# Layer-1 ScalarE schedule: where the sparse tile outputs are issued among the weight, sum-scaling and sign work, and how many are issued per chunk

A Trainium2 kernel in raw Bass, reviewed for correctness before it was run.

## The reference

~~~python
import numpy as np
import jax
import jax.numpy as jnp
def _softmax(x, axis=-1):
    return jax.nn.softmax(x, axis=axis)
def _gelu(x):
    return jax.nn.gelu(x, approximate=True)
def _silu(x):
    return jax.nn.silu(x)
def _sigmoid(x):
    return jax.nn.sigmoid(x)
def _layernorm(x, axis=-1, eps=1e-5):
    m = jnp.mean(x, axis=axis, keepdims=True)
    v = jnp.var(x, axis=axis, keepdims=True)
    return (x - m) / jnp.sqrt(v + eps)
def _scatter_add(tgt, idx, src, axis=0):
    return tgt.at[idx].add(src)
def _segment_sum(src, seg, n):
    return jax.ops.segment_sum(src, seg, n)
kernel_name = 'mk_adj_preln_d2_adj_256_02dfce'
def setup_inputs(seed: int = 0):
    np.random.seed(seed)
    _w = jnp.asarray
    def _rec_inputs():
        import jax
        import jax.numpy as jnp
        _gk = jax.random.key(seed)
        x = -0.000929 + 1 * jax.random.normal(jax.random.fold_in(_gk, 1), (8192, 256), jnp.float32)
        _a = jax.random.bernoulli(jax.random.fold_in(_gk, 2), 0.000488281, (8192, 8192))
        _a = jnp.logical_or(_a, jnp.swapaxes(_a, -1, -2))
        _a = jnp.logical_or(_a, jnp.eye(8192, dtype=bool))
        adj = _a.astype(jnp.int32)
        return x, adj
    x, adj = _rec_inputs()
    def _L0_gnn_setup():
        import jax, jax.numpy as jnp
        import numpy as np
        NEG_INF = -1000000000.0
        LEAKY_SLOPE = 0.2
        key = jax.random.key(seed)
        k1, k2, k3, k4 = jax.random.split(key, 4)
        N, F_IN, F_OUT = (4096, 256, 256)
        h = jax.random.normal(k1, (N, F_IN), dtype=jnp.float32)
        adj = jax.random.randint(k2, (N, N), 0, 2, dtype=jnp.int32)
        W = jax.random.normal(k3, (F_IN, F_OUT), dtype=jnp.float32) / np.sqrt(F_IN)
        a = jax.random.normal(k4, (2 * F_OUT,), dtype=jnp.float32) / np.sqrt(2 * F_OUT)
        return {'h': h, 'adj': adj, 'W': W, 'a': a}
    _L0_gnn_all = _L0_gnn_setup()
    _L0_gnn_in = {k: v for k, v in _L0_gnn_all.items() if k in ('W', 'a', )}
    del _L0_gnn_all
    def _L1_gnn_setup():
        import jax, jax.numpy as jnp
        import numpy as np
        N, D = (8192, 256)
        NEG_BIG = -9000000000000000.0
        key = jax.random.key(seed)
        k1, k2, k3 = jax.random.split(key, 3)
        h = jax.random.normal(k1, (N, D), dtype=jnp.float32)
        adj = jax.random.randint(k2, (N, N), 0, 2, dtype=jnp.int32)
        bound = np.sqrt(6.0 / (2 * D + 1)).astype(np.float32)
        a = jax.random.uniform(k3, (2 * D, 1), dtype=jnp.float32, minval=-bound, maxval=bound)
        return {'h': h, 'adj': adj, 'a': a}
    _L1_gnn_all = _L1_gnn_setup()
    _L1_gnn_in = {k: v for k, v in _L1_gnn_all.items() if k in ('a', )}
    del _L1_gnn_all
    return {
        "x": x,
        "adj": adj,
        "L0_gnn_W": _L0_gnn_in["W"],
        "L0_gnn_a": _L0_gnn_in["a"],
        "L1_gnn_a": _L1_gnn_in["a"],
    }
def reference(x, adj, L0_gnn_W, L0_gnn_a, L1_gnn_a):
    import jax
    import jax.numpy as jnp
    def _L0_gnn_ref(h, adj, W, a):
        import jax, jax.numpy as jnp
        import numpy as np
        NEG_INF = -1000000000.0
        LEAKY_SLOPE = 0.2
        Wh = h @ W
        F_OUT = Wh.shape[1]
        e_left = Wh @ a[:F_OUT]
        e_right = Wh @ a[F_OUT:]
        e = e_left[:, None] + e_right[None, :]
        e = jnp.where(adj == 0, jnp.float32(NEG_INF), e)
        attention = jax.nn.softmax(e, axis=1)
        h_prime = attention @ Wh
        return jax.nn.leaky_relu(h_prime, negative_slope=LEAKY_SLOPE)
    def _L1_gnn_ref(h, adj, a):
        import jax, jax.numpy as jnp
        import numpy as np
        N, D = (8192, 256)
        NEG_BIG = -9000000000000000.0
        d = h.shape[1]
        h1 = h @ a[:d]
        h2 = h @ a[d:]
        e = jax.nn.leaky_relu(h1 + h2.T, negative_slope=0.01)
        attention = jnp.where(adj > 0, e, NEG_BIG)
        attention = jax.nn.softmax(attention, axis=1)
        return attention @ h
    h = jnp.maximum(_layernorm(x, axis=-1), 0.0)
    x = x + _L0_gnn_ref(h, adj, L0_gnn_W, L0_gnn_a)
    h = jnp.maximum(_layernorm(x, axis=-1), 0.0)
    x = x + _L1_gnn_ref(h, adj, L1_gnn_a)
    return x
_drawn_inputs = setup_inputs
def setup_inputs(seed=0):
    import zlib
    import numpy as np
    out = dict(_drawn_inputs(seed))
    spreads = {}
    factors = {}
    for name, (base, spread) in spreads.items():
        noise = np.random.default_rng([zlib.crc32(name.encode()), seed]).standard_normal(out[name].shape)
        drawn = base * np.exp(spread * noise) if base else spread * noise
        out[name] = jnp.asarray(drawn.astype(out[name].dtype))
    for name, factor in factors.items():
        out[name] = (out[name] * factor).astype(out[name].dtype)
    return out
~~~

## The kernel before

This version deadlocked:

~~~text
DeadlockException: Deadlock detected!
simulate(): machine quiescent with 27 timeline(s) still parked — deadlock:
  core 0 I-10926: parked on SemWait { wait: SyncWait { sync_type: semaphore, id: 214, ant_name: Some("fac_ready"), wait_mode: sem_ge_imm, wait_value: Some(2), wait_reg: None }, receive_overhead_ns: 8 }
  core 0 I-10927: parked on DeviceAcquire { device: Engine { engine: Activation, component: WAIT_STAGE }, role: OTHER, parts: DeviceParts { mask: 65535, mode: 0 } }
  core 0 I-10928: parked on DeviceAcquire { device: Engine { engine: Activation, component: WAIT_STAGE }, role: OTHER, parts: DeviceParts { mask: 65535, mode: 0 } }
  core 0 I-10929: parked on DeviceAcquire { device: Engine { engine: Activation, component: WAIT_STAGE }, role: OTHER, parts: DeviceParts { mask: 65535, mode: 0 } }
  core 0 I-10931: parked on DeviceAcquire { device: Engine { engine: Activation, component: WAIT_STAGE }, role: OTHER, parts: DeviceParts { mask: 65535, mode: 0 } }
  core 0 I-10932: parked on DeviceAcquire { device: Engine { engine: Activation, component: WAIT_STAGE }, role: OTHER, parts: DeviceParts { mask: 65535, mode: 0 } }
  core 0 I-10934: parked on DeviceAcquire { device: Engine { engine: Activation, component: WAIT_STAGE }, role: OTHER, parts: DeviceParts { mask: 65535, mode: 0 } }
  core 0 I-10935: parked on DeviceAcquire { device: Engine { engine: Activation, component: WAIT_STAGE }, role: OTHER, parts: DeviceParts { mask: 65535, mode: 0 } }
[cut]
~~~

Parts that the change does not touch are left out, as marked.

~~~python
import concourse.bass as bass
from concourse import mybir
from contextlib import ExitStack
import math
EDGE = 0.000488281
MOST = 24
ND = 20
def slot_counts(n, tiles, rows):
    p = 2 * EDGE - EDGE * EDGE
    chance = [math.exp(math.lgamma(n) - math.lgamma(k + 1) - math.lgamma(n - k) + k * math.log(p)
                       + (n - 1 - k) * math.log(1 - p)) for k in range(MOST)]
    counts = []
    for m in range(tiles):
        c = 1
        while c < MOST:
            above = max(0.0, 1.0 - math.fsum(chance[:c]))
            r = tiles * rows
            if r * above + 4 * math.sqrt(r * above * (1 - above)) + 1 <= rows * m:
                break
            c += 1
        counts.append(c)
    return counts
def two_layer_graph_attention(nc, x, adj, w0, a0, a1, pack_w, key_w, key_pos, ident, tri, caps, row_ids, out):
    f32, f16 = mybir.dt.float32, mybir.dt.float16
    bf16, u16, i32 = mybir.dt.bfloat16, mybir.dt.uint16, mybir.dt.int32
    ALU = mybir.AluOpType
    ACT = mybir.ActivationFunctionType
    AX = mybir.AxisListType
    RMAX = bass.bass_isa.ReduceOp.max
    P = 128
    N, D = x.shape
    T = N // P
    EPS = 1e-5
    SLOPE0 = 0.2
    SLOPE1 = 0.01
    VS = 2048.0
    BITS = 16
    WPB = P // BITS
    ROW = D + 2
    DV = D + 1
    Q = 4
    QC = N // Q
    QB = QC // P
    XC = 8
    XB = 4
    LAG = 6
    UN = 4
    VU = 16
    NPK = 4
    PKL = 3
    NX = 4
    SP0 = ND
    NS = T - SP0
    assert NS % UN == 0 and UN == NX == NPK
    KW = 16
    KPB = P // KW
    NK = N // KW
    HK = NK // 2
    HT = 16
    KT = 2 * HT
    SLOTS = MOST
    DEG, OWN, H1S = SLOTS, SLOTS + 1, SLOTS + 2
    REC = SLOTS + 3
    KC = 20
    KC0 = 3
    NOTHING = -1e30
    SORT = NS + UN
    ROUNDS = 3
    pk_d = nc.dram_tensor("packed_adj", (T, P, T * WPB), u16).ap()
    x1_d = nc.dram_tensor("x_after_layer0", (T, P, D), f32).ap()
    h_d = nc.dram_tensor("h_of_layer1", (N + 1, ROW), f32).ap()
    rec_d = nc.dram_tensor("sorted_lists", (NS * P, REC), i32).ap()
    h1_d = nc.dram_tensor("h1_row", (T, P), f32).ap()
# ... lines 74 to 77 left out
    with outer:
        banks = outer.enter_context(nc.psum_tensor("banks", [P, 8, 512], f32))
        bank = [banks[:, i, :] for i in range(8)]
        h1all = outer.enter_context(nc.sbuf_tensor("h1all", [P, T], f32))
        h2all = outer.enter_context(nc.sbuf_tensor("h2all", [P, T], f32))
        rec = outer.enter_context(nc.sbuf_tensor("rec", [P, NS, REC], i32))
        rec_f = rec[:, :, :].bitcast(f32)
        capv = outer.enter_context(nc.sbuf_tensor("capv", [P, NS], f32))
        cnt = outer.enter_context(nc.sbuf_tensor("cnt", [P, NS], f32))
        full = outer.enter_context(nc.sbuf_tensor("full", [P, 4], f32))
        idf = outer.enter_context(nc.sbuf_tensor("idf", [P, P], f32))
        ctx = ExitStack()
        with ctx:
            def sb(name, shape, dt):
                return ctx.enter_context(nc.sbuf_tensor(name, shape, dt))
            def sem(name):
                return ctx.enter_context(nc.semaphore(name))
            SH = 4
            HV = sb("HV", [P, T + SH, ROW], f32)
            H = HV[:, SH:T + SH, :]
# ... lines 98 to 229 left out
            SPARSE, DENSE = SP0, -NS
            def stored(n):
                return 32 * min(n, NS // NX) + 16 * max(0, n - NS // NX)
            def offset(t):
                return SPARSE if t < NS else DENSE
            @block.sync
            def _(sp):
# ... lines 237 to 426 left out
            def _(dve):
# ... lines 428 to 503 left out
                def finish(t, b, n_in, reuse, kept, off):
                    dve.wait_ge(ysb_ready, t + 1)
                    nc.vector.scalar_tensor_tensor(lr[:, :], ysb[:, :], SLOPE0, ysb[:, :], ALU.mult,
                                                   ALU.max).then_inc(lr_ready, 1)
                    dve.wait_ge(lr_ready, t + 1)
                    dve.wait_ge(xt_in[b], n_in)
# ... lines 510 to 535 left out
                def extract(t, j, b):
# ... lines 537 to 539 left out
                    for h in range(2):
                        nc.vector.max(ktop[:, j, h * HT:h * HT + 8], keys[:, h * HK:(h + 1) * HK])\
                            .then_inc(top_ready, 1)
                    dve.wait_ge(top_ready, t * 6 + 2)
# ... lines 544 to 550 left out
                    for h in range(2):
                        nc.vector.max(ktop[:, j, h * HT + 8:h * HT + 16], kraw[:, h * HK:(h + 1) * HK])\
                            .then_inc(top_ready, 1)
                    dve.wait_ge(top_ready, t * 6 + 6)
                    nc.vector.memset(fence[:, 0:1], 0.0).then_inc(keys_used, 1)
                BITS_OPS = 10 + 5 * ROUNDS
                PER = BITS_OPS + 1
# ... lines 558 to 588 left out
                def decode_list(e, j):
                    nc.vector.memset(fence[:, 1:2], 0.0)
                    words = kc[:, j, :, :]
                    for i in range(SLOTS // 8):
                        top = c24[:, j, 8 * i:8 * i + 8]
                        nc.vector.max(top, words).then_inc(c24_ready, 1)
                        if i < SLOTS // 8 - 1:
                            dve.wait_ge(c24_ready, (e * UN + j) * 5 + 2 * i + 1)
# ... lines 597 to 600 left out
                def decode_end(e):
                    dve.wait_ge(c24_ready, (e * UN + UN) * 5)
                    nc.vector.tensor_copy(rec[:, bass.ds(e * UN, UN), 0:SLOTS], c24[:, :, :])
                    nc.vector.tensor_copy(cnt[:, bass.ds(e * UN, UN)], cnt8[:, :])
                    nc.vector.tensor_tensor(full[:, :], full[:, :], fl[:, :], ALU.max)\
                        .then_inc(dec_ready, 1)
                    dve.wait_ge(dec_ready, e * PER + PER)
# ... lines 608 to 624 left out
                def counts(t):
                    return (16 * ((t + 1) // NPK) or None, 16 * ((t - 1) // NX + 1),
                            stored((t - 1) // NX) or None, 3 * (t - 1) or None, offset(t - 2))
                def body(k, off, lists):
# ... lines 629 to 634 left out
                SCAN = [1 << i for i in range((NS - 1).bit_length())]
# ... lines 636 to 660 left out
                def sort_ranks():
                    at = KC + 4 + 2 * len(SCAN)
                    dve.wait_ge(rank_ps, 1)
                    nc.vector.tensor_copy(pbs[:, :], kps[0][:, 0:KC]).then_inc(sort_ready, 1)
                    dve.wait_ge(sort_ready, at + 1)
                    for i in range(KC):
                        nc.vector.scalar_tensor_tensor(prod[:, i, :], scana[:, i, :], pbs[:, i:i + 1],
                                                       member[:, i, :], ALU.add, ALU.mult)\
                            .then_inc(sort_ready, 1)
                    dve.wait_ge(sort_ready, at + 1 + KC)
                    nc.vector.reduce_sum(rsum[:, :], prod.rearrange("p k m -> p m k"), AX.X)\
                        .then_inc(sort_ready, 1)
                    dve.wait_ge(sort_ready, at + 2 + KC)
                    nc.vector.tensor_copy(rec_f[:, :, DEG], cnt[:, :])
                    nc.vector.tensor_copy(rec[:, :, OWN], own[:, :])
# ... lines 676 to 721 left out
                    pe.wait_ge(h_ready, t + 1)
                    if t >= 2:
                        pe.wait_ge(hT_ready, t - 1)
                    for c in range(2):
                        last = nc.tensor.transpose(tps[t % 2][:, c * P:(c + 1) * P],
                                                   H[:, t, c * P:(c + 1) * P], idf[:, :])
                    last.then_inc(tr_ready, 1)
                def project(t):
                    pe.wait_ge(hT_ready, t + 1)
                    if t >= 3:
                        pe.wait_ge(wh_ready, t - 2)
                    for c in range(2):
                        nc.tensor.matmul(wps[t % 3][:, 0:D], hT[:, t % 2, c, :], w_sb[:, c, :],
                                         start=(c == 0), stop=(c == 1))
                    for c in range(2):
                        last = nc.tensor.matmul(rps[:, t:t + 1], hT[:, t % 2, c, :], ucol[:, c:c + 1],
                                                start=(c == 0), stop=(c == 1))
                    last.then_inc(proj_ready, 1)
                def aggregate(t, b, v0_wait=False, reuse=True, half_way=None):
                    pe.wait_ge(adjT_ready, t + 1)
                    if reuse:
                        pe.wait_ge(ysb_ready, t - 1)
                    for jb in range(T):
                        if v0_wait:
                            pe.wait_ge(v0_ready, jb + 1)
                        for s in range(2):
                            last = nc.tensor.matmul(acc[b][:, 0:DV], adjT_h[:, b, jb, :],
                                                    V0[:, jb, s, 0:DV], start=(jb == 0 and s == 0),
                                                    stop=(jb == T - 1 and s == 1))
                        if half_way and jb == T // 2:
                            half_way()
                    last.then_inc(acc_ready, 1)
                for t in range(T):
                    transpose_h(t)
                    if t >= 1:
                        project(t - 1)
                project(T - 1)
                pack(0, 0, True)
                pe.wait_ge(wh_ready, T)
                pe.wait_ge(ones_set, 3)
                keys(0, 0, False)
                pack(1, 1, True)
                aggregate(0, 0, v0_wait=True, reuse=False)
                aggregate(1, 1, reuse=False, half_way=lambda: (pack(2, 0, False), keys(1, 1, False)))
                with pe.Fori(1, NS // 2) as k:
                    for b in range(2):
                        pack(k * 2 + b + 1, (b + 1) % 2, False)
                        keys(k * 2 + b, b)
                        aggregate(k * 2 + b, b)
                with pe.Fori(NS // 2, SORT // 2) as k:
                    for b in range(2):
                        pack(k * 2 + b + 1, (b + 1) % 2, False)
                        aggregate(k * 2 + b, b)
                for b in range(2):
                    pack(SORT + b + 1, (b + 1) % 2, False)
                    aggregate(SORT + b, b)
                pe.wait_ge(totals_ready, 1)
                nc.tensor.matmul(kps[0][:, 0:KC], trib[:, 0:P], sums2[:, 1, :], start=True, stop=False)
                nc.tensor.matmul(kps[0][:, 0:KC], trib[:, P:2 * P], sums2[:, 0, :], start=False, stop=True)\
                    .then_inc(rank_ps, 1)
                with pe.Fori(SORT // 2 + 1, T // 2 - 1) as k:
                    for b in range(2):
                        pack(k * 2 + b + 1, (b + 1) % 2, False)
                        aggregate(k * 2 + b, b)
                pack(T - 1, 1, False)
                aggregate(T - 2, 0)
                aggregate(T - 1, 1)
        G = 4
        NG = T // G
        NGD = SP0 // G
        GC = G * P
        CB = 4
        NC = T // CB
        C = NGD * NC
        HS = 4
        UB = 2
        NU = NC // UB
        HB = CB // 2
        RB = 4
        BIG = 2.0 ** 100
        BS = 6
        NBUF = 4
        LEAD = 3
        FIRST = 1.35
        OUT_LAG = 5
        slots = slot_counts(N, NS, P)
        batch = []
        for m in range(NS):
            parts = -(-slots[m] // BS)
            for i in range(parts):
                batch.append((m, slots[m] * i // parts, slots[m] * (i + 1) // parts))
        row = [(m, s, k) for k, (m, s0, s1) in enumerate(batch) for s in range(s0, s1)]
        begin = [row.index((m, s0, k)) for k, (m, s0, s1) in enumerate(batch)]
        at = [sum(slots[:m]) for m in range(NS + 1)]
        last = [max(k for k in range(len(batch)) if batch[k][0] == m) for m in range(NS)]
        fills = [sum(batch[i][2] - batch[i][1] for i in range(k % NBUF, k + 1, NBUF)) for k in range(len(batch))]
        pace = [FIRST * min(n, NC) + max(0, n - NC) for n in range(C)]
        rows_by = [len(row) * a // pace[-1] for a in pace]
        rows_by = [0] + [int(a) for a in rows_by]
        def lead_of(q):
            return sum(1 for b in begin if b < q + LEAD) if q < len(row) else len(batch)
        def ended(q):
            if q == len(row):
                return NS
            return sum(1 for m in range(NS - 1) if q > at[m + 1] + 3)
        ctx = ExitStack()
        with ctx:
            def sb(name, shape, dt):
                return ctx.enter_context(nc.sbuf_tensor(name, shape, dt))
            def sem(name):
                return ctx.enter_context(nc.semaphore(name))
            Vp = sb("Vp", [P, T, 2, ROW], f16)
            Vn = sb("Vn", [P, T, 2, ROW], f16)
            adjp = sb("adjp", [P, 2, UB * CB, GC], u16)
            adjp_h = adjp[:, :, :, :].bitcast(f16)
            adjn = sb("adjn", [P, 2, CB, GC], u16)
            adjn_h = adjn[:, :, :, :].bitcast(f16)
            adjn_b = adjn[:, :, :, :].bitcast(bf16)
            pkg = sb("pkg", [P, 2, G, T // 2 * WPB], u16)
            h1bc = sb("h1bc", [P, 2, GC], f32)
            hs = sb("hs", [P, HS, ROW], f32)
            x1g = sb("x1g", [P, G, D], f32)
            evn = hs[:, :, 0:D]
            early = x1g[:, :, :].rearrange("p g n -> p (g n)")
            E, sM, dM = [early[:, i * 2 * T:(i + 1) * 2 * T].rearrange("p (s t) -> p s t", s=2)
                         for i in range(3)]
            tM = early[:, 6 * T:7 * T]
            h1T = early[0:T, 7 * T:7 * T + P]
            sS = early[:, 9 * T:9 * T + 2 * NS].rearrange("p (s t) -> p s t", s=2)
            tS = early[:, 11 * T:11 * T + NS]
            exc = early[:, 12 * T:12 * T + NS]
            gat = sb("gat", [P, NBUF, BS, ROW], f32)
            sacc = sb("sacc", [P, 2, 2, DV], f32)
            sout = sb("sout", [P, 2, D], f32)
            e8 = sb("e8", [P, 2, 2, BS], f32)
            w8 = sb("w8", [P, 2, BS], f32)
            hb = sb("hb", [P, 2, NS], f32)
            srd = sb("srd", [P, 2], f32)
            M1 = sb("M1", [P, 4], f32)
            red_in = sb("red_in", [P, 3], f32)
            red = sb("red", [P, 3], f32)
            flag = sb("flag", [P, 1], f32)
            redi = sb("redi", [P, 1], i32)
            Es = sb("Es", [P, 2, T], f32)
            nh2 = sb("nh2", [P, T], f32)
            ab = idf[:, :].rearrange("p (s t) -> p s t", s=2)
            den2 = cnt[:, 0:2 * G].rearrange("p (s g) -> p s g", s=2)
            den = cnt[:, 2 * G:3 * G]
            rd = cnt[:, 3 * G:4 * G]
            fac = cnt[:, 4 * G:6 * G].rearrange("p (s g) -> p s g", s=2)
            h_in = [sem(f"h_in{i}") for i in range(HS)]
            pkg_in = [sem(f"pkg_in{i}") for i in range(2)]
            h1bc_in = [sem(f"h1bc_in{i}") for i in range(2)]
            x1g_in = sem("x1g_in")
            h1T_ps = sem("h1T_ps")
            h1T_sb = sem("h1T_sb")
            h1_out = sem("h1_out")
            exc_ready = sem("exc_ready")
            mx_ready = sem("mx_ready")
            M_all = sem("M_all")
            flag_ready = sem("flag_ready")
            redi_ready = sem("redi_ready")
            nh2_ready = sem("nh2_ready")
            negM_ready = sem("negM_ready")
            E_ready = sem("E_ready")
            Es_ready = sem("Es_ready")
            sM_ready = sem("sM_ready")
            s01_ready = sem("s01_ready")
            tM_ready = sem("tM_ready")
            dM_ready = sem("dM_ready")
            sS_ready = sem("sS_ready")
            ab_ready = sem("ab_ready")
            vhi1_ready = sem("vhi1_ready")
            v_ready = sem("v_ready")
            sign_ready = sem("sign_ready")
            bits_ready = sem("bits_ready")
            pos_ready = sem("pos_ready")
            neg_ready = sem("neg_ready")
            unit_used = sem("unit_used")
            pos_taken = sem("pos_taken")
            evn_ready = sem("evn_ready")
            den2_ready = sem("den2_ready")
            den_ready = sem("den_ready")
            rd_ready = sem("rd_ready")
            fac_ready = sem("fac_ready")
            o_ready = sem("o_ready")
            o_out = sem("o_out")
            gat_in = [sem(f"gat_in{i}") for i in range(NBUF)]
            e8_ready = sem("e8_ready")
            w8_ready = sem("w8_ready")
            hb_ready = sem("hb_ready")
            sacc_ready = sem("sacc_ready")
            row_added = sem("row_added")
            srd_ready = sem("srd_ready")
            so_ready = sem("so_ready")
            so_out = [sem(f"so_out{i}") for i in range(2)]
            block = ctx.enter_context(nc.Block())
            @block.sync
            def _(sp):
                def load_words(g, half):
                    at = half * (T // 2 * WPB)
                    sp.dma_start(pkg[:, half, :, :],
                                 pk_d[bass.ds(g * G, G), :, at:at + T // 2 * WPB]
                                 .rearrange("g p n -> p g n")).then_inc(pkg_in[half], 16)
                def load_h1(g, b):
                    sp.dma_start(h1bc[:, b, :], h1_d[bass.ds(g * G, G), :]
                                 .rearrange("g p -> (g p)").rearrange("(o n) -> o n", o=1)
                                 .partition_broadcast(P)).then_inc(h1bc_in[b], 16)
                for b in range(HS):
                    sp.dma_start(hs[:, b, :], h_d[b * P + 1:(b + 1) * P + 1, :]).then_inc(h_in[b], 16)
                load_words(0, 0)
# ... lines 933 to 959 left out
                        sp.wait_ge(bits_ready, g * NU + NU)
                        load_words(g + 1, 1)
                    if h1s:
                        sp.wait_ge(sign_ready, (g * NC + NC) * 2)
                        load_h1(g + 2, b)
                for g in range(NGD):
                    group(g, g % 2, g < NGD - 1, g < NGD - 2, g == 0)
                store_out(NGD - 1)
                sp.wait_ge(o_out, NGD * 16)
                for b in range(2):
                    sp.wait_ge(so_out[b], NS // 2 * 16)
                with sp.If(sp.value_load(redi[0:1, 0:1]) > 0):
                    load_words(NGD, 0)
                    load_words(NGD, 1)
                    load_h1(NGD, NGD % 2)
                    load_h1(NGD + 1, (NGD + 1) % 2)
                    even = NGD + 2 + NGD % 2
                    for g in range(NGD, even):
                        group(g, g % 2, True, True, g == NGD)
                    with sp.Fori(even // 2, NG // 2 - 1) as k:
                        for b in range(2):
                            group(k * 2 + b, b, True, True, False)
                    group(NG - 2, 0, True, False, False)
                    group(NG - 1, 1, False, False, False)
                    store_out(NG - 1)
                    sp.wait_ge(o_out, NG * 16)
            @block.gpsimd
            def _(pool):
                pool.wait_ge(mx_ready, 1)
                nc.gpsimd.partition_all_reduce(red[:, :], red_in[:, :], P, RMAX).then_inc(M_all, 1)
                def scatter(m):
                    pool.wait_ge(so_ready, m + 1)
                    pool.indirect_dma_start(
                        out, bass.IndirectOffsetOnAxis(ap=rec[:, m, OWN:OWN + 1], axis=0),
                        sout[:, m % 2, :], None, compute_op=ALU.add).then_inc(so_out[m % 2], 16)
                done = 0
                for k, (m, s0, s1) in enumerate(batch):
                    if k >= NBUF:
                        pool.wait_ge(row_added, begin[k - NBUF + 1])
                    for s in range(s0, s1):
                        pool.indirect_dma_start(
                            gat[:, k % NBUF, s - s0, :], None, h_d,
                            bass.IndirectOffsetOnAxis(ap=rec[:, m, s:s + 1], axis=0))\
                            .then_inc(gat_in[k % NBUF], 16)
                    while done < NS and last[done] + OUT_LAG <= k:
                        scatter(done)
                        done += 1
                for m in range(done, NS):
                    scatter(m)
            @block.scalar
            def _(act):
                act.wait_ge(negM_ready, 2)
                nc.scalar.activation(E[:, 0, :], h2all[:, :], ACT.Exp, bias=M1[:, 2:3])\
                    .then_inc(E_ready, 1)
                nc.scalar.activation(E[:, 1, :], h2all[:, :], ACT.Exp, scale=SLOPE1, bias=M1[:, 3:4])\
                    .then_inc(E_ready, 1)
                act.wait_ge(dM_ready, 2)
                act.wait_ge(h1T_ps, 1)
                nc.scalar.activation(ab[:, :, :], dM[:, :, :], ACT.Exp).then_inc(ab_ready, 1)
                act.wait_ge(Es_ready, 1)
                def high_halves(t, j, n_in):
                    act.wait_ge(h_in[j], n_in)
                    for s, V in ((0, Vp), (1, Vn)):
                        nc.scalar.activation(V[:, t, 0, :], hs[:, j, :], ACT.Copy,
                                             scale=Es[:, s, t:t + 1]).then_inc(vhi1_ready, 1)
                def signs(u, n, g2, c, h, reuse):
                    if reuse:
                        act.wait_ge(unit_used, u - RB + 1)
                    for jb in range(h * HB, (h + 1) * HB):
                        j = c * CB + jb
                        i = nc.scalar.activation(adjn_b[:, c % 2, jb, :], h1bc[:, g2, :], ACT.Relu,
                                                 scale=-BIG, bias=nh2[:, j:j + 1])
                    i.then_inc(sign_ready, 1)
                def scale_sums(g, first):
                    act.wait_ge(fac_ready, g * 2 + 2)
                    if not first:
                        act.wait_ge(o_ready, g * G)
                    for i in range(G):
                        nc.scalar.activation(evn[:, i, :], bank[2 * i + 1][:, 0:D], ACT.Copy,
                                             scale=fac[:, 1, i:i + 1]).then_inc(evn_ready, 1)
                def weights(k):
                    m, s0, s1 = batch[k]
                    act.wait_ge(gat_in[k % NBUF], 16 * fills[k])
                    if k >= 2:
                        act.wait_ge(w8_ready, k - 1)
                    for i, scale in ((0, 1.0), (1, SLOPE1)):
                        nc.scalar.activation(e8[:, k % 2, i, 0:s1 - s0], gat[:, k % NBUF, 0:s1 - s0, DV],
                                             ACT.Exp, scale=scale, bias=hb[:, i, m:m + 1]).then_inc(e8_ready, 1)
                def tile_out(m):
                    act.wait_ge(srd_ready, m + 1)
                    if m >= 2:
                        act.wait_ge(so_out[m % 2], m // 2 * 16)
                    nc.scalar.activation(sout[:, m % 2, :], sacc[:, m % 2, 0, 0:D], ACT.Copy,
                                         scale=srd[:, m % 2:m % 2 + 1]).then_inc(so_ready, 1)
                act.wait_ge(nh2_ready, 1)
                act.wait_ge(h1bc_in[0], 16)
                act.wait_ge(hb_ready, 2)
                for h in range(2):
                    signs(h, 0, 0, 0, h, False)
                weighed = out_done = 0
                for n in range(C):
                    g, c = n // NC, n % NC
                    if g == 0:
                        for j in range(CB):
                            high_halves(c * CB + j, j % HS, (c * CB + j) // HS * 16 + 16)
                    for k in range(weighed, lead_of(rows_by[n + 1])):
                        weights(k)
                        weighed = k + 1
                    if g > 0 and c == 0:
                        scale_sums(g - 1, g == 1)
                    if n + 1 < C:
                        g1, c1 = (n + 1) // NC, (n + 1) % NC
                        if c1 == 0:
                            act.wait_ge(h1bc_in[g1 % 2], 16 * (g1 // 2 + 1))
                        for h in range(2):
                            signs(2 * n + 2 + h, n + 1, g1 % 2, c1, h, 2 * n + 2 + h >= RB)
                    for m in range(out_done, ended(rows_by[n])):
                        tile_out(m)
                        out_done = m + 1
                for m in range(out_done, NS):
                    tile_out(m)
                scale_sums(NGD - 1, NGD == 1)
                with act.If(act.value_load(redi[0:1, 0:1]) > 0):
                    def dense(g, g2, n_in, tail):
                        act.wait_ge(h1bc_in[g2], n_in)
                        for c in range(NC):
                            for h in range(2):
                                signs((g * NC + c) * 2 + h, g * NC + c, g2, c, h, True)
                            if c == 0 and tail:
                                scale_sums(g - 1, False)
                    even = NGD + 1 + (NGD + 1) % 2
                    for g in range(NGD, even):
                        dense(g, g % 2, 16 * (g // 2 + 1), g > NGD)
                    with act.Fori(even // 2, NG // 2) as k:
                        for b in range(2):
                            dense(k * 2 + b, b, k * 16 + 16, True)
                    scale_sums(NG - 1, False)
            @block.vector
            def _(dve):
                nc.vector.tensor_tensor(exc, rec_f[:, :, DEG], capv[:, :], ALU.subtract).then_inc(exc_ready, 1)
                nc.vector.reduce_max(red_in[:, 0:1], h2all[:, :], AX.X)
                nc.vector.reduce_max(red_in[:, 1:2], full[:, :], AX.X)
                dve.wait_ge(exc_ready, 1)
                nc.vector.reduce_max(red_in[:, 2:3], exc, AX.X).then_inc(mx_ready, 1)
                dve.wait_ge(h1T_ps, 1)
                nc.vector.tensor_copy(h1T[:, :], bank[7][0:T, 0:P]).then_inc(h1T_sb, 1)
                nc.vector.tensor_scalar(nh2[:, :], h2all[:, :], -BIG, None, ALU.mult)\
                    .then_inc(nh2_ready, 1)
                dve.wait_ge(M_all, 1)
                Mh = red[:, 0:1]
                nc.vector.tensor_scalar(M1[:, 2:3], Mh, -1.0, None, ALU.mult).then_inc(negM_ready, 1)
                nc.vector.tensor_scalar(M1[:, 3:4], Mh, -SLOPE1, None, ALU.mult)\
                    .then_inc(negM_ready, 1)
                nc.vector.tensor_tensor(flag[:, :], red[:, 1:2], red[:, 2:3], ALU.max).then_inc(flag_ready, 1)
                nc.vector.tensor_scalar(sM[:, 0, :], h1all[:, :], Mh, None, ALU.add)\
                    .then_inc(sM_ready, 1)
                nc.vector.tensor_scalar(sS[:, 0, :], rec_f[:, :, H1S], Mh, None, ALU.add)\
                    .then_inc(sS_ready, 1)
                dve.wait_ge(flag_ready, 1)
                nc.vector.tensor_scalar(redi[:, :], flag[:, :], 0.0, None, ALU.is_gt).then_inc(redi_ready, 1)
                dve.wait_ge(sM_ready, 1)
                nc.vector.tensor_scalar(sM[:, 1, :], sM[:, 0, :], SLOPE1, None, ALU.mult)\
                    .then_inc(s01_ready, 1)
                dve.wait_ge(sS_ready, 1)
                nc.vector.tensor_scalar(sS[:, 1, :], sS[:, 0, :], SLOPE1, None, ALU.mult)\
                    .then_inc(sS_ready, 1)
                dve.wait_ge(s01_ready, 1)
                nc.vector.tensor_tensor(tM[:, :], sM[:, 0, :], sM[:, 1, :], ALU.max).then_inc(tM_ready, 1)
                dve.wait_ge(sS_ready, 2)
                nc.vector.tensor_tensor(tS, sS[:, 0, :], sS[:, 1, :], ALU.max).then_inc(sS_ready, 1)
                dve.wait_ge(tM_ready, 1)
                for s in range(2):
                    nc.vector.tensor_tensor(dM[:, s, :], sM[:, s, :], tM[:, :], ALU.subtract)\
                        .then_inc(dM_ready, 1)
                dve.wait_ge(sS_ready, 3)
                for s in range(2):
                    nc.vector.tensor_tensor(sS[:, s, :], sS[:, s, :], tS, ALU.subtract).then_inc(sS_ready, 1)
                dve.wait_ge(E_ready, 2)
                nc.vector.tensor_scalar(Es[:, :, :], E[:, :, :], VS, None, ALU.mult).then_inc(Es_ready, 1)
                dve.wait_ge(sS_ready, 5)
                dve.wait_ge(negM_ready, 2)
                for s in range(2):
                    nc.vector.tensor_scalar(hb[:, s, :], sS[:, s, :], M1[:, 2 + s:3 + s], None, ALU.add)\
                        .then_inc(hb_ready, 1)
                dve.wait_ge(Es_ready, 1)
                def low_halves(t, j):
                    for s, V in ((0, Vp), (1, Vn)):
                        dve.wait_ge(vhi1_ready, 2 * t + s + 1)
                        nc.vector.scalar_tensor_tensor(V[:, t, 1, :], hs[:, j, :],
                                                       Es[:, s, t:t + 1], V[:, t, 0, :],
                                                       ALU.mult, ALU.subtract).then_inc(v_ready, 1)
                def unpack(n, g, c, reuse):
                    if c % (NC // 2) == 0:
                        dve.wait_ge(pkg_in[c // (NC // 2)], g * 16 + 16)
                    if reuse:
                        dve.wait_ge(unit_used, (n - UB) * 2)
                    words = pkg[:, c // (NC // 2), :, :].rearrange("p g (t w) -> p t g w", w=WPB)
                    for k in range(BITS):
                        dst = adjp[:, c // UB % 2, :, :].rearrange("p t (g i) -> p t g i", g=G)\
                            [:, :, :, k * WPB:(k + 1) * WPB]
                        src = words[:, c % (NC // 2) * CB:(c % (NC // 2) + UB) * CB, :, :]
                        if k <= 14:
                            i = nc.vector.tensor_scalar(dst, src, 1 << k, 14 - k, ALU.bitwise_and,
                                                        ALU.logical_shift_left)
                        else:
                            i = nc.vector.tensor_scalar(dst, src, 1 << k, k - 14, ALU.bitwise_and,
                                                        ALU.logical_shift_right)
                    i.then_inc(bits_ready, 1)
                def masks(c):
                    at = c % UB * CB
                    return (adjp[:, c // UB % 2, at:at + CB, :].rearrange("p t i -> p (t i)"),
                            adjn[:, c % 2, :, :].rearrange("p t i -> p (t i)"))
                def negatives(n, g, c):
                    both, part = masks(c)
                    if c % UB == 0:
                        dve.wait_ge(bits_ready, g * NU + c // UB + 1)
                    dve.wait_ge(sign_ready, n * 2 + 2)
                    nc.vector.tensor_tensor(part, both, part, ALU.bitwise_and).then_inc(neg_ready, 1)
                def positives(n, c):
                    both, part = masks(c)
                    dve.wait_ge(neg_ready, n + 1)
                    nc.vector.tensor_tensor(both, both, part, ALU.bitwise_xor).then_inc(pos_ready, 1)
                def take_sums(g):
                    dve.wait_ge(unit_used, (g * NC + NC) * 2)
# ... lines 1184 to 1207 left out
                def larger(k):
# ... lines 1209 to 1212 left out
                    nc.vector.tensor_tensor(w8[:, k % 2, 0:b], e8[:, k % 2, 0, 0:b], e8[:, k % 2, 1, 0:b],
                                            ALU.max).then_inc(w8_ready, 1)
                def add_row(q):
                    m, s, k = row[q]
# ... lines 1217 to 1230 left out
                def join(m):
                    dve.wait_ge(row_added, at[m + 1])
                    nc.vector.tensor_tensor(sacc[:, m % 2, 0, :], sacc[:, m % 2, 0, :], sacc[:, m % 2, 1, :],
                                            ALU.add).then_inc(sacc_ready, 1)
# ... lines 1235 to 1252 left out
                for n in range(C):
                    g, c = n // NC, n % NC
                    q0, q1 = rows_by[n], rows_by[n + 1]
                    cuts = (min(q0 + 1, q1), min(q0 + 3, q1))
                    if c % UB == 0:
# ... lines 1258 to 1322 left out
_INS = ['x', 'adj', 'L0_gnn_W', 'L0_gnn_a', 'L1_gnn_a']
def kernel(**inputs):
# ... lines 1325 to 1330 left out
    def add(name, a):
        arrays[name] = a
        args.append(nc.dram_tensor(name, a.shape, _mybir.dt.from_np(a.dtype), kind="ExternalInput").ap())
# ... lines 1334 to 1348 left out
    out = nc.dram_tensor("out", inputs["x"].shape, _mybir.dt.float32, kind="ExternalOutput").ap()
    two_layer_graph_attention(nc, *args, out)
    r = run(nc, [arrays], core_ids=[0])
    return r.results[0]["out"]
~~~

## The change

The second layer runs dense groups and gathered sparse tiles together, and ScalarE serves both from one in-order stream. The change moves the finished sparse tiles' `tile_out` to the front of each chunk. It adds `awaited(q)`, which counts the tile outputs VectorE needs before it can add rows up to `q`, and issues those before `scale_sums`. VectorE should then never stop on a `sacc` slot whose release sits behind a ScalarE wait on VectorE itself.

~~~diff
--- before.py
+++ after.py
@@ -823,8 +823,10 @@
         def ended(q):
             if q == len(row):
                 return NS
             return sum(1 for m in range(NS - 1) if q > at[m + 1] + 3)
+        def awaited(q):
+            return max(0, sum(1 for m in range(NS) if at[m] < q) - 2)
         ctx = ExitStack()
         with ctx:
             def sb(name, shape, dt):
                 return ctx.enter_context(nc.sbuf_tensor(name, shape, dt))
@@ -1061,22 +1063,25 @@
                     g, c = n // NC, n % NC
                     if g == 0:
                         for j in range(CB):
                             high_halves(c * CB + j, j % HS, (c * CB + j) // HS * 16 + 16)
+                    for m in range(out_done, ended(rows_by[n])):
+                        tile_out(m)
+                        out_done = m + 1
                     for k in range(weighed, lead_of(rows_by[n + 1])):
                         weights(k)
                         weighed = k + 1
+                    for m in range(out_done, awaited(rows_by[n + 1])):
+                        tile_out(m)
+                        out_done = m + 1
                     if g > 0 and c == 0:
                         scale_sums(g - 1, g == 1)
                     if n + 1 < C:
                         g1, c1 = (n + 1) // NC, (n + 1) % NC
                         if c1 == 0:
                             act.wait_ge(h1bc_in[g1 % 2], 16 * (g1 // 2 + 1))
                         for h in range(2):
                             signs(2 * n + 2 + h, n + 1, g1 % 2, c1, h, 2 * n + 2 + h >= RB)
-                    for m in range(out_done, ended(rows_by[n])):
-                        tile_out(m)
-                        out_done = m + 1
                 for m in range(out_done, NS):
                     tile_out(m)
                 scale_sums(NGD - 1, NGD == 1)
                 with act.If(act.value_load(redi[0:1, 0:1]) > 0):
~~~

## The check

The check is the build for the chip, then a run in the instruction-level simulator with its race detector on. The run must end, and the outputs must be finite and agree with the reference within bounds. The ways it can end:

A. it passes
B. a data race: two accesses to the same memory (SBUF, PSUM or DRAM) that nothing orders, a PSUM bank conflict among them
C. a semaphore race: a wait that different increments can meet, or an increment or clear that is not ordered with a wait and can change what the wait sees
D. deadlock or hang: instructions wait on each other for ever, whether the build finds the cycle, the simulator stops, or the run times out
E. NaN or inf turns up in an output or on the way
F. wrong values: finite, but they differ from the reference by more than the check allows
G. a read of memory that was never written or still holds another tile's data, or an access out of bounds
H. the build refuses the kernel: no space, an operand or instruction that the hardware rules do not allow, or a check of the builder such as low-precision accumulation
I. the chip stops the program with an error

## The review, before the run

**Cause of the old stop.** ScalarE was parked on `fac_ready >= 2`, which is `scale_sums(0, True)` at n=16.

- `slot_counts` with NS=44 gives about 24, 16, 14, 14, 13, 13, 12, 12, … down to 5, 5, 4. The sum is 420 or 421, because tile 9 lies on a boundary.
- So `at` = 0, 24, 40, 54, 68, 81, 94, 106, 118, … and `rows_by[15..17]` = 94, 100, 107.
- VectorE adds row 106 in chunk 16. That is tile 7's first row, and it reuses `sacc[:, 1]`, so it needs `tile_out(5)`, meaning `so_ready` 6.
- The old ScalarE had issued only `ended(94)` = 5 outputs. The sixth stood behind `scale_sums`, which closes a cycle if the sums are taken after the rows.

**Does the new order break the cycle?**

- At n=16 `ended(100)` = 6, so `tile_out(5)` now comes first. `awaited(107)` = 8 − 2 = 6 agrees.
- n=32: rows 182..187, `ended` 13, `awaited` 13.
- n=48: rows 261..266, 21 and 21.
- n=64: rows 341..346, 30 and 30.
- At every group boundary nothing needed is left behind `scale_sums`.

**Can the earlier `tile_out` wait on something later in ScalarE's stream?**

- `ended(rows_by[n])` names tiles whose reciprocal belongs to VectorE's chunks up to n−1. Those chunks use signs and weights issued by ScalarE's chunk n−1.
- `awaited` exceeds `ended` only where a chunk of 5 rows covers both a tile's tail and the next tile's start, so slots ≤ 7. That gives n=66 (tile 31, reciprocal by row 351, needed at row 355), n=73 and n=74. None has c=0.
- There ScalarE waits inside chunk n for an early row of the same chunk. This is safe if VectorE's chunk n needs only `signs` n, which the prologue's `signs` for chunk 0 suggests.

**Weights before the awaited outputs.** `weights(k)` needs `w8_ready >= k - 1`, so `larger(k-2)`.

- With 7-slot tiles the batches are 3 and 4 rows. At n=66 the largest k begins at row 358 or earlier, so k−2 begins at 351 or earlier, before blocked row 355.
- The 5- and 6-slot tiles have one batch each and leave more room.

**Pool chain.** A gather of batch k can sit behind `scatter(m)` when `last[m] + OUT_LAG <= k-1`.

- Five batches hold at least 17 rows, and `begin[k] < q1 + 3`. So q0 is at least `at[m+1]` + 10, and `ended` has already issued that `tile_out`.
- `tile_out(m)` also waits for `so_out[m % 2] >= m // 2 * 16`. `scatter(m-2)` follows a gather that needs `row_added` only up to `begin[last[m-2] + 2]`, at or before `at[m]`. There is no cycle.

**Counts.** `out_done` is shared by all loops, and an empty range results when `ended` trails `awaited`. Each m is issued once and in order, so `so_ready` still equals m+1 for VectorE and pool. The tail loop issues tiles 42 and 43.

**Rounding.** `pace[-1]` is a tie that rounds to 84.59999…. The products 421·pace and 420·pace both round up, so `rows_by[80]` reaches the full row count.

**Buffers.** `sout` is protected by `so_out`. `srd` and `sacc` are protected by `srd_ready` and `so_ready`. The moved activations touch no PSUM and do not share `e8` or `evn`. No operand, dtype, shape or arithmetic changes.

**Least trust.** The hidden part of VectorE's chunk loop deserves it: where `take_sums`, the `evn_ready` wait and the last tile's join stand. ScalarE's tail issues `tile_out(43)` before `scale_sums(NGD - 1)`, so VectorE must produce that reciprocal before waiting on the last scaled sums. The special case in `ended` for `q == len(row)` suggests it does. The old run stopped at the first group boundary, so everything later in this configuration is unproven by it.

A 75%, B 4%, C 2%, D 12%, E 1%, F 4%, G 1%, H 1%, I 0%.

Forecast: A

## The result

The version passed the check.

## Why

**What the two runs decide.** The earlier version stopped with ScalarE parked on `fac_ready` at `wait_value: Some(2)`. In `scale_sums` the wait is `act.wait_ge(fac_ready, g * 2 + 2)`, so this is g = 0, issued at n = 16. The change moves or adds only `tile_out` calls, and the new version passes. A missing `tile_out` was therefore part of the cycle.

**Code order of the two sides.** In the old ScalarE stream, `scale_sums(0, True)` came first, then the next `signs`, then the `tile_out` loop. ScalarE, at `scale_sums`, waits for VectorE's `fac_ready`. VectorE, by inference, stands at a row add ahead of that increment and waits for the `tile_out` that follows `scale_sums`. The VectorE lines of the log and the body of `add_row` are not printed, so VectorE's half is inferred.

**The count at the first boundary.** `slot_counts` gives 24, 16, 14, 14, 13, 13, 12, 12, and so on, so `at` runs 0, 24, 40, 54, 68, 81, 94, 106. `rows_by[16]` is 100 and `rows_by[17]` is 107, whether the total is 420 or 421.
- Row 106 is the first of tile 7, which takes `sacc[:, 1]` from tile 5.
- The old stream had issued `ended(rows_by[15])` = 5 outputs, tiles 0 to 4.
- The new loop at the front issues `ended(100)` = 6, because 100 > 94 + 3. Tile 5 is then out before `scale_sums`.
- `awaited(107)` is 8 − 2 = 6, so the added loop alone would also cover this boundary.
- The later boundaries agree: n = 32 gives 13 and 13, n = 48 gives 21 and 21, n = 64 gives 30 and 30.

**Where the added loop does work alone.** At n = 66, `ended` gives 31 and `awaited` gives 32. The same gap of one appears at n = 73 and n = 74. None of these has c = 0. With the move alone, those outputs would come at the front of the following chunk. Whether that would stop is not run.

**Why the earlier `tile_out` does not block itself.** The front loop names only tiles that end more than three rows before `rows_by[n]`. Their weights, and the signs of VectorE's chunks up to n − 1, were issued in ScalarE's earlier chunks. `tile_out(5)` also waits for `so_out[1]` at 32, which means `scatter(1)` and `scatter(3)`. By the batch count, `last[3]` is 12, so `scatter(3)` follows the gathers of batch 17. Those wait for `begin[14]` = 72 rows, well under the 100 that are due before chunk 16.

**Counts.** Both loops and the tail share `out_done`, and a range whose end lies below its start is empty. Each m is issued once and in order, so `so_ready` still means m + 1 outputs for `pool.wait_ge(so_ready, m + 1)`.

**A small slip that could break it (not run).** With − 1 in place of − 2, `awaited(rows_by[5])`, which is `awaited(26)`, would already be 1, and ScalarE would wait for tile 0 at n = 4. By the margin in `ended`, tile 0 is promised only after row 27, which is chunk 5. The `signs` of chunk 5 stand behind that wait. Where VectorE really takes that reciprocal is not printed.

**Not settled.** The exact places of `take_sums`, `join` and the reciprocal in VectorE's loop are not printed. Nor is it shown whether the dense branch under `act.If` ran, or whether either half of the change would pass alone.

## On a chip

The change moves only ScalarE activations and adds no new kind of access, so its semaphore argument, which rests on the code, should carry over; no chip run is shown. The unchanged `scatter` adds into `out` through an indirect DMA, and the Trainium skill's page "DMA: Bandwidth & Descriptors" says that a row index repeated in one such DMA keeps a single addend. That the `OWN` indices are unique is not shown in the printed lines.

## The review in hindsight

The forecast was right. The step that decided it was the count at n = 16: row 106 opens tile 7, the old stream had issued five outputs, and `ended(100)` now gives six ahead of `scale_sums`. Repeating the count at n = 32, 48 and 64, and finding the three chunks where `awaited` leads, closed the later boundaries, which the old run had never reached.

Some numbers were tied to one total without saying so. "So `rows_by[15..17]` = 94, 100, 107" holds for 421 rows; 420 rows give 93, 100, 107. `ended` is 5 for both 93 and 94, so nothing follows from it. The rows given for n = 32, 64 and 66 are also those of 421 rows; with 420 they and the tile starts there are one lower, and `ended` and `awaited` come out the same.

The statement that VectorE's chunk n needs only the signs of chunk n was taken from the prologue, because the loop is not printed. The review named that hidden loop as the place of least trust and left 12% on a deadlock, which is fair.

## What to carry to other kernels

When one in-order engine serves two interleaved jobs, list each wait in its stream and check that everything the signalling engine needs first is issued ahead of that wait. Do the count at every boundary, since a run that stopped at the first one proves nothing about the later ones. When issues are moved earlier, check the opposite direction too: the moved instruction's own waits must not depend on anything later in the same stream.
